# A change to a kernel

A Trainium2 kernel in raw Bass. Each change is traced through the code before it is run; then its result is given, and at the end why.

## The inputs

The reference program's inputs, by name, type and shape:

~~~text
L0_attn_x: float32 [8, 512, 128]
L0_attn_w_qkv: float32 [384, 128]
L0_attn_w_proj: float32 [128, 128]
L0_attn_b_proj: float32 [128]
L0_ffn_gamma: float32 [128]
L0_ffn_beta: float32 [128]
L0_ffn_Wg: float32 [8, 128]
L0_ffn_W1: float32 [8, 128, 512]
L0_ffn_b1: float32 [8, 512]
L0_ffn_W2: float32 [8, 512, 128]
L0_ffn_b2: float32 [8, 128]
L0_c: float32 [8, 128]
L0_wmod: float32 [128, 768]
L1_attn_Wq: float32 [128, 128]
L1_attn_bq: float32 [128]
L1_attn_Wk: float32 [128, 128]
L1_attn_bk: float32 [128]
L1_attn_Wv: float32 [128, 1024]
L1_attn_bv: float32 [1024]
L1_attn_gamma: float32 [128]
L1_attn_beta: float32 [128]
L1_ffn_gate_w: float32 [8, 128]
L1_ffn_expert_w: float32 [8, 128, 128]
L1_c: float32 [8, 128]
L1_wmod: float32 [128, 768]
~~~

## The kernel

This version passes the check below. Parts that the changes do not touch are left out, as marked.

~~~python
import concourse.bass as bass
from concourse import mybir
from contextlib import ExitStack
f32 = mybir.dt.float32
bf16 = mybir.dt.bfloat16
ALU = mybir.AluOpType
ACT = mybir.ActivationFunctionType
AX = mybir.AxisListType
P = 128
B, S, D = 8, 512, 128
PAIRS = B // 2
NT = 2 * S // P
# ... lines 13 to 15 left out
E = 8
F = 512
FC = F // P
H0, DH0 = 16, 8
H1, DH1 = 8, 16
KX = DH0 * H0 + H0
# ... lines 22 to 28 stand in the diff
    def loop(self, i, stage):
        self.base += self.n
        self.i, self.stage, self.per, self.n = i, stage, STEPS[stage], 0
    def end(self, turns):
        assert self.n == self.per, (self.stage, self.n, "steps in a turn, not", self.per)
        self.base, self.i, self.n = self.base + turns * self.per, None, 0
    def count(self, ins):
        ins.then_inc(self.sem, 1)
        self.n += 1
    def wait(self, back=0):
        if self.i is None:
            self.eng.wait_ge(self.sem, self.base + self.n - back)
        else:
            self.eng.wait_ge(self.sem, self.i * self.per + (self.base + self.n - back))
    def link(self, ins):
        self.count(ins)
        self.wait()
def build(nc, io, out):
    ctx = ExitStack()
    with ctx:
        ctx.enter_context(nc.allow_non_contiguous_dma(reason="small weights, laid out by columns once"))
        def sb(name, shape, dt=f32):
            return ctx.enter_context(nc.sbuf_tensor(name, shape, dt))
        def sem(name):
            return ctx.enter_context(nc.semaphore(name))
        X = sb("X", [P, PAIRS * NT, D])
        modb = sb("modb", [P, 2, PAIRS, 6, D])
        gbias = sb("gbias", [P, PAIRS, D])
        identf = sb("identf", [P, P])
# ... lines 58 to 63 left out
        expT = sb("expT", [P, E, D])
        wgT = sb("wgT", [P, E])
# ... lines 66 to 75 stand in the diff
        gam1 = sb("gam1", [P, 1])
        bet1 = sb("bet1", [P, 1])
        wqkv1 = sb("wqkv1", [P, 3, D])
        bqkv1 = sb("bqkv1", [P, 3, D])
        Hb = sb("Hb", [P, NT, D])
        Zb = sb("Zb", [P, NT, D])
        xT = sb("xT", [P, NT * P])
        st = sb("st", [P, NT, 6])
        mom = sb("mom", [P, NT, 2])
# ... lines 85 to 88 left out
        rstd = sb("rstd", [P, NT])
        A1 = sb("A1", [P, 16384])
        A2 = sb("A2", [P, 6144])
        PS = ctx.enter_context(nc.psum_tensor("PS", [P, 8, 512], f32))
        PSf = PS[:, :, :].rearrange("p b n -> p (b n)")
# ... lines 94 to 100 stand in the diff
        a2 = A2[:, :]
        wv_raw = a1[:, 0:8 * D].rearrange("p (o j) -> p o j", j=8)
        bv_raw = a1[:, 8 * D:16 * D].rearrange("p (o j) -> p o j", j=8)
        wmod = a1[:, 16 * D:28 * D].rearrange("p (l n) -> p l n", l=2)
# ... lines 105 to 107 left out
        def modrow(blk, pair, j):
            return modb[:, blk, pair, j, :].unsqueeze(1).broadcast_to([P, NT, D])
        def tiles(buf, pair):
            return buf[:, bass.ds(pair * NT, NT), :]
        s_silu, s_mod, s_modc, s_wT, s_wTc, s_wx = (sem(n) for n in (
            "silu_exp", "mod_in_psum", "mod_copied", "weights_transposed", "weights_copied", "weights_in_place"))
# ... lines 114 to 122 stand in the diff
                                    "qk", "v", "term1", "rest", "terms", "scores", "maxsplit", "maxT", "scoresT",
                                    "probs", "pv", "out", "outT", "x"))
        c_free = [sem(f"c_banks{k}_free") for k in range(2)]
        t_out = [sem(f"c_terms_out{k}") for k in range(2)]
        s_in = [sem(f"c_stacks_in{k}") for k in range(2)]
        m_in = [sem(f"c_max_in{k}") for k in range(2)]
        k_in = sem("c_pattern_in")
        split = [nc.dram_tensor(f"split{k}", [2, 3, P, S], bf16, kind="Internal").ap() for k in range(2)]
        d_h, d_tr, d_hT, d_lg, d_mm, d_sel, d_x, d_out = (
            sem("d_" + n) for n in ("h", "tr", "hT", "logits", "expert", "selected", "x", "out"))
        def stats_and_normalise(v, own, src, dst, turn, done=None):
            for t in range(NT):
                last = nc.vector.bn_stats(st[:, t, :], src(t))
            last.then_inc(stats_ready, 1)
            v.wait_ge(rstd_ready, turn)
            for t in range(NT):
                last = nc.vector.tensor_scalar(dst[:, t, :], src(t), mom[:, t, 0:1], rstd[:, t:t + 1],
                                               ALU.subtract, ALU.mult)
            if done is None:
                own.link(last)
            else:
                last.then_inc(done, 1)
        def moments(p, own, turn):
            tt = nc.gpsimd.tensor_tensor
            p.wait_ge(stats_ready, turn)
            own.count(tt(mom[:, :, :], st[:, :, 1:3], st[:, :, 4:6], ALU.add))
            own.link(tt(dm[:, :], st[:, :, 1], st[:, :, 4], ALU.subtract))
            own.count(tt(mom[:, :, :], mom[:, :, :], scales[:, :, :], ALU.mult))
            own.link(tt(dm[:, :], dm[:, :], half[:, :], ALU.mult))
            own.link(tt(dm[:, :], dm[:, :], dm[:, :], ALU.mult))
            own.link(tt(dm[:, :], dm[:, :], mom[:, :, 1], ALU.add))
            own.link(tt(dm[:, :], dm[:, :], epst[:, :], ALU.add))
            tt(rstd[:, :], dm[:, :], mhalf[:, :], ALU.pow).then_inc(rstd_ready, 1)
        NORMS = {"A": 1, "B": 2, "C": 2, "D": 1}
        NB = {"A": 0}
# ... lines 158 to 172 left out
        oa, o = take(a1, 2 * S, o)
        oaT, o = take(a1, 2 * S, o)
        k_e, k_r, phik, oa = (x.rearrange("p (b c d) -> p b c d", b=2, c=NC) for x in (k_e, k_r, phik, oa))
        vx = vx.rearrange("p (b c d) -> p b c d", b=2, c=NC)
# ... lines 177 to 201 stand in the diff
        kst = [w2f[:, 2048:4096].bitcast(bf16).rearrange("p (h n) -> p h n", h=H1), kst12[:, 0], kst12[:, 1]]
        terms = [m0f.bitcast(bf16)[:, 3072 * k:3072 * (k + 1)].rearrange("p (t j n) -> p t j n", t=2, j=3)
                 for k in range(2)]
        rest = w1f[:, 0:1024].rearrange("p (t n) -> p t n", t=2)
# ... lines 206 to 211 stand in the diff
        mT = sb("mT", [12, 2, S], bf16)
# ... lines 213 to 216 left out
        dm2 = sb("dm2", [P, 1])
# ... lines 218 to 223 stand in the diff
            if k < HEADS:
                ITEMS.append(("s1", k // H1, k % H1))
            if 0 <= k - LAG < HEADS:
                ITEMS.append(("s2", (k - LAG) // H1, (k - LAG) % H1))
# ... lines 228 to 433 left out
        def stage_c_tensor(pe):
# ... lines 435 to 437 left out
            for at, (kind, b, h, n, u) in enumerate(schedule()):
# ... lines 439 to 505 left out
                if kind == "fin":
                    pe.wait_ge(c_ot, 4 * (b + 1))
                    for g in range(2):
                        ps = take(g)
# ... lines 510 to 513 left out
        def transpose_tiles(pe, src, done):
            for t in range(NT):
                last = nc.tensor.transpose(bank(t // 4)[:, P * (t % 4):P * (t % 4) + P], src[:, t, :], identf[:, :])
                if t % 4 == 3:
                    last.then_inc(done, 1)
        @block.sync
        def _(eng):
            eng.dma_start(cT[:, 0, :], io["L0_c"].rearrange("b d -> d b")).then_inc(ld["c"], 16)
            eng.dma_start(cT[:, 1, :], io["L1_c"].rearrange("b d -> d b")).then_inc(ld["c"], 16)
            eng.dma_start(wmod[:, 0, :], io["L0_wmod"]).then_inc(ld["mod"], 16)
            eng.dma_start(wmod[:, 1, :], io["L1_wmod"]).then_inc(ld["mod"], 16)
            for b in range(B):
                eng.dma_start(X[QL * (b % 2):QL * (b % 2 + 1), NT * (b // 2):NT * (b // 2 + 1), :],
                              io["L0_attn_x"][b].rearrange("(h q) d -> q h d", q=QL)).then_inc(ld["x"], 16)
# ... lines 528 to 538 stand in the diff
                for bb in range(2):
                    eng.dma_start(out[2 * pair + bb].rearrange("(h q) d -> q h d", q=QL),
                                  X[QL * bb:QL * (bb + 1), NT * pair:NT * (pair + 1), :]).then_inc(d_out, 16)
            eng.wait_ge(d_out, 16 * B)
        @block.gpsimd
        def _(p):
            own = Own(p, own_p)
            nc.gpsimd.memset(identf[:, :], 0.0).then_inc(own_p, 1)
# ... lines 547 to 558 left out
            for m in (identf, identb):
                own.count(nc.gpsimd.affine_select(out=m[:, :], in_=m[:, :], compare_op=ALU.not_equal, fill=1.0,
                                                  base=0, pattern=[[-1, P]], channel_multiplier=1))
            own.count(nc.gpsimd.tensor_copy(prio[:, :], cwide[:, 0, 0, 0:E].bitcast(mybir.dt.int32)))
            for c0, cols in ((0, [[-DH0, H0], [0, DH0]]), (D, [[-DH0, H0]])):
                part = blockmask[:, c0:c0 + (D if c0 == 0 else H0)]
                own.wait()
                own.count(nc.gpsimd.affine_select(out=part, in_=part, compare_op=ALU.is_ge, fill=0.0, base=0,
                                                  pattern=cols, channel_multiplier=1))
                own.wait()
                own.count(nc.gpsimd.affine_select(out=part, in_=part, compare_op=ALU.is_ge, fill=0.0, base=DH0 - 1,
# ... lines 570 to 575 stand in the diff
                                                  fill=-1.0, base=-4 * i, pattern=[[-1, 4], [0, S]],
                                                  channel_multiplier=1))
            own.wait()
            nc.gpsimd.memset(rstd[:, :], 0.0).then_inc(consts, 1)
# ... lines 580 to 585 stand in the diff
                with p.Fori(0, PAIRS) as i:
                    own.loop(i, "P" + stage)
                    for j in range(k):
                        moments(p, own, i * k + (NB[stage] + j + 1))
                own.end(PAIRS)
        @block.scalar
        def _(a):
            a.dma_start(wqkv_raw, io["L0_attn_w_qkv"].rearrange("(t p) d -> p t d", p=P)).then_inc(ld["w0"], 16)
            a.dma_start(wproj_raw, io["L0_attn_w_proj"]).then_inc(ld["w0"], 16)
            a.dma_start(exp_raw, io["L1_ffn_expert_w"].rearrange("e f h -> f e h")).then_inc(ld["w0"], 16)
            a.dma_start(bproj[:, :], io["L0_attn_b_proj"].unsqueeze(0).broadcast_to([P, D])).then_inc(ld["bc"], 16)
# ... lines 597 to 613 left out
            with a.Fori(0, PAIRS) as i:
# ... lines 615 to 623 left out
                for bb in range(2):
                    a.wait_ge(a_kv, i * 2 + (bb + 1))
                    kv = bank(4 + 2 * bb, 2).rearrange("p (c n) -> p c n", c=NC)
                    nc.scalar.activation(k_e[:, bb], kv[:, :, 0:D], ACT.Exp)
                    nc.scalar.activation(k_r[:, bb], kv[:, :, 0:D], ACT.Relu)
                    nc.scalar.copy(vx[:, bb, :, 0:D], kv[:, :, D:2 * D]).then_inc(a_act, 1)
                for bb in range(2):
# ... lines 631 to 658 stand in the diff
                    a.wait_ge(d_tr, i * 2 + (j + 1))
                    nc.scalar.copy(xT[:, 512 * j:512 * j + 512], bank(j)).then_inc(d_hT, 1)
        @block.vector
        def _(v):
# ... lines 663 to 667 left out
            v.wait_ge(consts, 1)
# ... lines 669 to 701 left out
            for i in range(PAIRS):
# ... lines 703 to 731 left out
                nc.vector.tensor_tensor(Zb[:, :, :], bank(2, 2).rearrange("p (t d) -> p t d", t=NT),
# ... lines 733 to 802 stand in the diff
                own.loop(i, "D")
                xt = tiles(X, i)
                g = gw
                stats_and_normalise(v, own, lambda t: X[:, i * NT + t, :], Zb, i + (NB["D"] + 1))
                own.link(nc.vector.tensor_tensor(Zb[:, :, :], Zb[:, :, :], modrow(1, i, 4), ALU.mult))
                nc.vector.tensor_tensor(Hb[:, :, :], Zb[:, :, :], modrow(1, i, 3), ALU.add).then_inc(d_h, 1)
                v.wait_ge(d_h, i + 1)
                v.wait_ge(d_lg, i + 1)
                lg = bank(2)[:, 0:NT * E].rearrange("p (t e) -> p t e", t=NT)
# ... lines 812 to 814 left out
                own.link(nc.vector.tensor_reduce(g["m1"], g["w"], axis=AX.X, op=ALU.max))
                own.link(nc.vector.tensor_tensor(g["oh1"], g["w"], over_experts(g["m1"]), ALU.is_equal))
# ... lines 817 to 833 left out
        def _(pe):
# ... lines 835 to 855 left out
            for i in range(PAIRS):
# ... lines 857 to 889 left out
                for t in range(NT):
                    last = nc.tensor.matmul(bank(2 + t // 4)[:, D * (t % 4):D * (t % 4) + D], oaT[:, P * t:P * t + P], wprojT,
# ... lines 892 to 953 stand in the diff
                transpose_tiles(pe, Hb, d_tr)
# ... lines 955 to 976 left out
    arrays, io = {}, {}
# ... lines 978 to 980 left out
        io[name] = nc.dram_tensor(f"in_{name}_dram", a.shape, _mybir.dt.from_np(a.dtype), kind="ExternalInput").ap()
# ... lines 982 to 985 left out
~~~

## The check

Each version is built for the chip and then run in the instruction-level simulator with its race detector on. The run must end, and the outputs must be finite and agree with the reference within bounds. A version can fail by a data race, a semaphore race, a deadlock, NaN or inf, wrong values, a read of memory that it has not written, or a refusal by the build. The simulator fills memory that was never written with NaN and refuses most reads of bytes that still belong to an earlier tile. The race detector takes semaphore waits and drains, with what follows from them, as order. Queue order serves between TensorE's matmuls and transposes, except in the row-tile case below; on another engine it does not order a compute instruction's write after an earlier compute instruction's read, whatever the distance. It also counts as data races, when nothing orders them, two engines on one PSUM bank and 32-partition quadrant, reads included; two matmuls from different row tiles of one tiling mode into one bank and quadrant; and two Pool instructions in which different Q7 cores both read or both write the same 16 partitions, the cores being counted from each operand's start partition. A wait on an engine's compute instruction covers its earlier compute instructions. Most reads of SBUF or PSUM bytes last written under another tensor's name are refused, padding included.

## Change 1, to the kernel above

~~~diff
--- before.py
+++ after.py
@@ -22,7 +22,11 @@
 KS = 6 * DH1
 KM = KS + 12
 LAG = 6
-STEPS = {"D": 72, "PA": 7, "PB": 14, "PD": 7}
+TILES = 2 * NT + E - 1
+TG = (TILES + 3) // 4
+WR = 4
+WROW = F + FC * D + FC
+STEPS = {"D": 72, "PA": 7, "PD": 7}
 class Own:
     def __init__(self, eng, sem):
         self.eng, self.sem, self.base, self.n, self.i, self.per = eng, sem, 0, 0, None, 0
@@ -66,10 +70,7 @@
         gateT = sb("gateT", [P, E])
         cT = sb("cT", [P, 2, B])
         cs = sb("cs", [P, 2, B])
-        W1 = sb("W1", [P, E, F])
-        W2 = sb("W2", [P, E, FC, D])
-        b1c = sb("b1c", [P, E, FC])
-        b2r = sb("b2r", [E, D])
+        wbuf = sb("wbuf", [P, 8192])
         bproj = sb("bproj", [P, D])
         gam0 = sb("gam0", [P, 1])
         bet0 = sb("bet0", [P, 1])
@@ -94,7 +95,7 @@
         def bank(b, n=1):
             return PSf[:, 512 * b:512 * (b + n)]
         own_v, own_p, own_a = sem("own_v"), sem("own_p"), sem("own_a")
-        ld = {k: sem("ld_" + k) for k in ("c", "mod", "x", "w0", "wg", "moe", "w1", "v", "bc", "d")}
+        ld = {k: sem("ld_" + k) for k in ("c", "mod", "x", "w0", "wg", "w1", "v", "bc", "d", "wd")}
         consts = sem("consts")
         stats_ready, rstd_ready = sem("stats_ready"), sem("rstd_ready")
         a1 = A1[:, :]
@@ -114,9 +115,16 @@
         a_h, a_tr, a_hT, a_q, a_kv, a_act, a_phi, a_kvx, a_kvb, a_num, a_o, a_oT, a_oTs, a_pr, a_ga = (
             sem("a_" + n) for n in ("h", "tr", "hT", "q", "kv", "act", "phi", "kvx", "kvb", "num", "o", "oT", "oTs",
                                     "proj", "gated"))
-        b_z, b_tr, b_xT, b_lg, b_l, b_e, b_g, b_gT, b_gTs, b_b2, b_mm, b_ge, b_y, b_ac, b_ac0 = (
-            sem("b_" + n) for n in ("z", "tr", "xT", "logits", "shifted", "exp", "gates", "gT", "gTs",
-                                    "b2", "hidden", "gelu", "y", "acc", "acc_begun"))
+        (b_n2, b_h, b_z, b_tr, b_lg, b_l, b_mask, b_rank, b_et, b_pos, b_xt, b_xe, b_mm, b_ge, b_y, b_ye, b_cb,
+         ga_in, zx) = (
+            sem("b_" + n) for n in ("first_norm", "modulated", "z", "tr", "logits", "shifted", "mask", "ranks",
+                                    "tile_experts", "slots", "slots_turned", "slots_scaled", "hidden", "gelu", "y", "y_read",
+                                    "combined", "gathered", "slots_zeroed"))
+        b_free = [sem(f"b_banks{k}_free") for k in range(2)]
+        sc_out = [sem(f"b_scattered{k}") for k in range(2)]
+        ys_out = [sem(f"b_y_stored{k}") for k in range(2)]
+        x_in = [sem(f"b_slots_in{k}") for k in range(3)]
+        w_in = [sem(f"b_weights_in{k}") for k in range(4)]
         (c_ready, c_n2, c_h, c_z, c_tr, c_bq, c_bqs, c_wq, c_qk, c_v, c_t1, c_rest, c_T, c_s1, c_mx, c_mt, c_s2, c_p,
          c_pv, c_ot, c_fT, c_x) = (
             sem("c_" + n) for n in ("ready", "first_norm", "modulated", "z", "tr", "bias_turned", "bias", "wq_in_place",
@@ -177,25 +185,49 @@
         kvb = kvb.rearrange("p (b n) -> p b n", b=2)
         rden = rden.rearrange("p (b c h) -> p b c h", b=2, c=NC)
         xTb = xT[:, :].rearrange("p (b n) -> p b n", b=2)
-        hid = a1[:, 0:2 * FC * 512].rearrange("p (r f n) -> p r f n", r=2, f=FC)
-        acc = a1[:, 4096:4096 + NT * D].rearrange("p (t d) -> p t d", t=NT)
-        gb_ = 4096 + NT * D
+        hs = a1[:, 0:1024].rearrange("p (r f n) -> p r f n", r=2, f=FC)
+        xq = a1[:, 1024:2048].rearrange("p (r n) -> p r n", r=2)
+        ys = a1[:, 2048:3072].rearrange("p (r t d) -> p r t d", r=2, d=D)
+        xg = a1[:, 3072:3072 + 24 * D].rearrange("p (t d) -> p t d", d=D)
+        yt = a1[:, 6144:8192].rearrange("p (k t d) -> p k t d", k=2, d=D)
+        gb_ = 9728
         gw = {}
-        for k in ("l", "p", "w", "oh1", "oh2", "p2", "g"):
+        for k in ("l", "p", "w", "oh1", "oh2", "p2"):
             gw[k] = a1[:, gb_:gb_ + NT * E].rearrange("p (t e) -> p t e", t=NT)
             gb_ += NT * E
-        for k in ("m", "s", "t1", "t2", "m1", "den", "rd", "c1", "c2"):
+        for k in ("m", "s", "t1", "t2", "m1", "den", "rd"):
             gw[k] = a1[:, gb_:gb_ + NT]
             gb_ += NT
-        gates = [gw["g"], a1[:, 13312:13312 + NT * E].rearrange("p (t e) -> p t e", t=NT)]
-        xTs = [xT[:, :], a1[:, 12288:12288 + NT * P]]
-        gTs = a1[0:E, gb_:gb_ + NT * P]
+        def small(n, *shape):
+            nonlocal gb_
+            gb_ += n
+            names = "abc"[:len(shape)]
+            x = a1[:, gb_ - n:gb_]
+            return x.rearrange("p (%s) -> p %s" % (" ".join(names), " ".join(names)), **dict(zip(names, shape))) \
+                if len(shape) > 1 else x
+        mask = small((NT + 1) * E, NT + 1, E)
+        cc = small(4 * NT, 2, 2, NT)
+        sq, pm = small(E * E, E, E), small(NT * E, NT, E)
+        tl, st8, en = small(E), small(E), small(E)
+        ex, ef = small(TILES * (E - 1), TILES, E - 1), small(TILES)
+        posf = small(2 * NT, 2, NT)
+        posi = [small(2 * NT, 2, NT).bitcast(mybir.dt.int32) for _ in range(2)]
+        et = [small(TILES).bitcast(mybir.dt.int32) for _ in range(2)]
+        hb = [Hb[:, :, :], small(NT * D, NT, D)]
+        z2 = [small(NT * D, NT, D) for _ in range(2)]
+        wst = wbuf[:, 0:WR * WROW].rearrange("p (r n) -> p r n", r=WR)
+        upper, ones = small(P), small(P)
+        before, thr = small(E * E, E, E), small(24)
+        b2s = small(WR * D, WR, D)
+        assert gb_ <= 16384
+        wd = nc.dram_tensor("experts_by_row", [E, P, WROW], f32, kind="Internal").ap()
+        xs = [nc.dram_tensor(f"slots_in{k}", [TILES * P, D], f32, kind="Internal").ap() for k in range(2)]
+        yd = [nc.dram_tensor(f"slots_out{k}", [TILES * P, D], f32, kind="Internal").ap() for k in range(2)]
         probs = a1.rearrange("p (r h c n) -> p r h c n", r=2, h=4, c=NC)
         def over_experts(x):
             return x.unsqueeze(2).broadcast_to([P, NT, E])
         prio_b = prio[:, :].unsqueeze(1).broadcast_to([P, NT, E])
-        w1f = W1[:, :, :].rearrange("p e f -> p (e f)")
-        w2f = W2[:, :, :, :].rearrange("p e c d -> p (e c d)")
+        w1f, w2f = wbuf[:, 0:4096], wbuf[:, 4096:8192]
         m0f = modb[:, 0].rearrange("p r j d -> p (r j d)")
         kst12 = sb("kst12", [P, 2, H1, S], bf16)
         qst = [a2.bitcast(bf16)[:, H1 * S * k:H1 * S * (k + 1)].rearrange("p (h n) -> p h n", h=H1) for k in range(3)]
@@ -206,6 +238,7 @@
         vv = w1f[:, 1024:4096].rearrange("p (b c h k) -> p b c h k", b=3, c=NC, h=H1)
         OT = w2f[:, 0:2048].rearrange("p (g r b q) -> p g r b q", g=2, r=8, b=2)
         Fb = wa[:, :, :]
+        zero = kst12[:, 1, 0, 0:2 * D].bitcast(f32)
         mxs = sb("mxs", [P, 2, NC, 4])
         mxr = sb("mxr", [P, NC, 4])
         mxt = sb("mxt", [P, 2, NC, 12], bf16)
@@ -218,6 +251,294 @@
         rd1 = bqkv1[:, 0, 0:64].rearrange("p (g r h) -> p g r h", g=2, r=8)
         def psb(b):
             return bank(b).bitcast(bf16)
+        ITEMS_B = []
+        def route(i, kinds):
+            ITEMS_B.extend((kind, i, 0) for kind in kinds)
+        route(0, ("n1", "n2", "n3", "n4", "tr", "lg", "rank", "sc", "xl"))
+        ITEMS_B.append(("xt", 0, 0))
+        AT = {2: ("n1",), 5: ("n2",), 7: ("n3",), 9: ("n4",), 11: ("tr",), 13: ("lg",), 16: ("rank",), 18: ("sc",),
+              20: ("xl",)}
+        for i in range(PAIRS + 1):
+            for T in range(TILES):
+                if i < PAIRS:
+                    ITEMS_B.append(("e", i, T))
+                    if T % 4 == 2 and T // 4 + 1 < TG:
+                        ITEMS_B.append(("xt", i, T // 4 + 1))
+                    if i + 1 < PAIRS and T == TILES - 1:
+                        ITEMS_B.append(("xt", i + 1, 0))
+                if i and T == 1:
+                    ITEMS_B.append(("ga", i - 1, 0))
+                if i and T == 4:
+                    ITEMS_B.append(("cb", i - 1, 0))
+                if i + 1 < PAIRS:
+                    route(i + 1, AT.get(T, ()))
+        TURN_B = {"n1": 1, "n2": 1, "n3": 2, "n4": 2}
+        RING_B = ("tr", "lg", "rank")
+        use_b, u = {}, 0
+        for item in ITEMS_B:
+            use_b[item] = u
+            u += item[0] in RING_B
+        def pair_b(u):
+            return bank(2 * (u % 2), 2)
+        def b_emptied(eng, kind, i):
+            u = use_b[kind, i, 0]
+            eng.wait_ge(b_free[u % 2], u // 2 + 1)
+        def group_end(T):
+            return T % 4 == 3 or T == TILES - 1
+        def stage_b_sync(eng):
+            regs = {}
+            def weights(n):
+                i, T = divmod(n, TILES)
+                if T == 0:
+                    eng.wait_ge(b_et, i + 1)
+                if n >= WR:
+                    eng.wait_ge(b_y, n - WR + 1)
+                e = eng.value_load(et[i % 2][0:1, T:T + 1], min_val=0, max_val=E - 1)
+                eng.dma_start(wst[:, n % WR, :], wd[bass.ds(e, 1)].rearrange("e p n -> p (e n)")).then_inc(w_in[n % WR], 16)
+                eng.dma_start(b2s[0:1, n % WR, :], io["L0_ffn_b2"][bass.ds(e, 1)]).then_inc(w_in[n % WR], 16)
+            eng.wait_ge(ld["wd"], 16 * (1 + FC + FC))
+            for kind, i, T in ITEMS_B:
+                n, q = TILES * i + T, TG * i + T // 4
+                if kind == "xl":
+                    if i == 0:
+                        for k in range(WR - 1):
+                            weights(k)
+                    eng.wait_ge(sc_out[i % 2], 256 * (i // 2 + 1))
+                    for j in range(3):
+                        lo, hi = 8 * j, min(8 * j + 8, TILES)
+                        if i:
+                            eng.wait_ge(b_xt, TG * (i - 1) + 2 * j + 2)
+                        eng.dma_start(xg[:, lo:hi, :], xs[i % 2][P * lo:P * hi].rearrange("(t p) d -> p t d", p=P))\
+                            .then_inc(x_in[j], 16)
+                if kind == "e":
+                    if n + WR - 1 < TILES * PAIRS:
+                        weights(n + WR - 1)
+                    if T >= 2 and group_end(T - 2) or T == TILES - 1:
+                        for k in [T - 2] * group_end(T - 2) + [T] * (T == TILES - 1):
+                            q = TG * i + k // 4
+                            lo, hi = P * (k // 4 * 4), P * (k + 1)
+                            eng.wait_ge(b_ye, q + 1)
+                            eng.dma_start(yd[i % 2][lo:hi].rearrange("(t p) d -> p t d", p=P),
+                                          ys[:, q % 2, 0:(hi - lo) // P, :]).then_inc(ys_out[q % 2], 16)
+        def stage_b_gpsimd(p, own):
+            turn = NB["B"]
+            for kind, i, T in ITEMS_B:
+                if kind == "n1" or kind == "n3":
+                    moments(p, own, NB["B"] + 2 * i + TURN_B[kind])
+                if kind == "n2":
+                    p.wait_ge(b_n2, i + 1)
+                    own.link(nc.gpsimd.tensor_tensor(Zb[:, :, :], Zb[:, :, :], modrow(0, i, 4), ALU.mult))
+                    if i >= 2:
+                        p.wait_ge(b_cb, i - 1)
+                    nc.gpsimd.tensor_tensor(hb[i % 2], Zb[:, :, :], modrow(0, i, 3), ALU.add).then_inc(b_h, 1)
+                if kind == "sc":
+                    p.wait_ge(b_pos, i + 1)
+                    p.wait_ge(b_z, i + 1)
+                    if i == 0:
+                        p.wait_ge(zx, 32)
+                    for k in range(2):
+                        for t in range(NT):
+                            nc.gpsimd.indirect_dma_start(
+                                xs[i % 2], bass.IndirectOffsetOnAxis(ap=posi[i % 2][:, k, t:t + 1], axis=0),
+                                z2[i % 2][:, t, :], None).then_inc(sc_out[i % 2], 16)
+                if kind == "ga":
+                    for k in range(2):
+                        p.wait_ge(ys_out[k], 16 * 3 * (i + 1))
+                    if i:
+                        p.wait_ge(b_cb, i)
+                    for k in range(2):
+                        for t in range(NT):
+                            nc.gpsimd.indirect_dma_start(
+                                yt[:, k, t, :], None, yd[i % 2],
+                                bass.IndirectOffsetOnAxis(ap=posi[i % 2][:, k, t:t + 1], axis=0)).then_inc(ga_in, 16)
+        def stage_b_scalar(a):
+            for kind, i, T in ITEMS_B:
+                n, q, u = TILES * i + T, TG * i + T // 4, use_b[kind, i, T]
+                if kind == "tr":
+                    a.wait_ge(b_tr, i + 1)
+                    for j in range(2):
+                        last = nc.scalar.activation(xT[:, 512 * j:512 * j + 512], pair_b(u)[:, 512 * j:512 * j + 512],
+                                                    ACT.Identity, bias=bet0[:, :], scale=gam0[:, :])
+                    last.then_inc(b_free[u % 2], 1)
+                if kind == "lg":
+                    a.wait_ge(b_l, i + 1)
+                    nc.scalar.activation(gw["p"], gw["l"], ACT.Exp).then_inc(b_free[u % 2], 1)
+                if kind == "xt":
+                    q = TG * i + T
+                    w = P * min(4, TILES - 4 * T)
+                    a.wait_ge(b_xt, q + 1)
+                    if q >= 2:
+                        a.wait_ge(b_mm, TILES * ((q - 2) // TG) + min(4 * ((q - 2) % TG) + 4, TILES))
+                    nc.scalar.activation(xq[:, q % 2, 0:w], bank(4)[:, 0:w], ACT.Identity, bias=bet0[:, :],
+                                         scale=gam0[:, :]).then_inc(b_xe, 1)
+                if kind == "e":
+                    a.wait_ge(b_mm, n + 1)
+                    if n >= 2:
+                        a.wait_ge(b_y, n - 1)
+                    for fc in range(FC):
+                        last = nc.scalar.activation(hs[:, n % 2, fc, :], bank(5 + n % 2)[:, P * fc:P * fc + P],
+                                                    ACT.Gelu_apprx_tanh, bias=wst[:, n % WR, 2 * F + fc:2 * F + fc + 1])
+                    last.then_inc(b_ge, 1)
+                    for k in [T - 1] * (T > 0 and group_end(T - 1)) + [T] * (T == TILES - 1):
+                        q = TG * i + k // 4
+                        w = P * (k % 4 + 1)
+                        a.wait_ge(b_y, TILES * i + k + 1)
+                        if q >= 2:
+                            a.wait_ge(ys_out[q % 2], 16 * (q // 2))
+                        nc.scalar.copy(ys[:, q % 2, 0:k % 4 + 1, :], bank(7)[:, 0:w].rearrange("p (t d) -> p t d", d=D))\
+                            .then_inc(b_ye, 1)
+        def stage_b_vector(v, own):
+            for kind, i, T in ITEMS_B:
+                u = use_b[kind, i, T]
+                h, z, g = hb[i % 2], z2[i % 2], gw
+                if kind == "n1":
+                    for t in range(NT):
+                        last = nc.vector.bn_stats(st[:, t, :], X[:, i * NT + t, :])
+                    last.then_inc(stats_ready, 1)
+                if kind == "n2":
+                    v.wait_ge(rstd_ready, NB["B"] + 2 * i + 1)
+                    if i:
+                        v.wait_ge(b_h, i)
+                    for t in range(NT):
+                        last = nc.vector.tensor_scalar(Zb[:, t, :], X[:, i * NT + t, :], mom[:, t, 0:1],
+                                                       rstd[:, t:t + 1], ALU.subtract, ALU.mult)
+                    last.then_inc(b_n2, 1)
+                if kind == "n3":
+                    v.wait_ge(b_h, i + 1)
+                    for t in range(NT):
+                        last = nc.vector.bn_stats(st[:, t, :], h[:, t, :])
+                    last.then_inc(stats_ready, 1)
+                if kind == "n4":
+                    v.wait_ge(rstd_ready, NB["B"] + 2 * i + 2)
+                    if i >= 2:
+                        v.wait_ge(sc_out[i % 2], 256 * (i // 2))
+                    for t in range(NT):
+                        last = nc.vector.tensor_scalar(z[:, t, :], h[:, t, :], mom[:, t, 0:1],
+                                                       rstd[:, t:t + 1], ALU.subtract, ALU.mult)
+                    last.then_inc(b_z, 1)
+                if kind == "lg":
+                    v.wait_ge(b_lg, i + 1)
+                    lg = pair_b(u)[:, 0:NT * E].rearrange("p (t e) -> p t e", t=NT)
+                    own.link(nc.vector.tensor_reduce(g["m"], lg, axis=AX.X, op=ALU.max))
+                    nc.vector.tensor_tensor(g["l"], lg, over_experts(g["m"]), ALU.subtract).then_inc(b_l, 1)
+                    b_emptied(v, "lg", i)
+                    own.link(nc.vector.tensor_reduce(g["s"], g["p"], axis=AX.X, op=ALU.add))
+                    own.link(nc.vector.reciprocal(g["s"], g["s"]))
+                    own.link(nc.vector.tensor_tensor(g["p"], g["p"], over_experts(g["s"]), ALU.mult))
+                    def first_of_largest(p, t, oh):
+                        own.link(nc.vector.tensor_reduce(g[t], g[p], axis=AX.X, op=ALU.max))
+                        own.link(nc.vector.tensor_tensor(g["w"], g[p], over_experts(g[t]), ALU.is_ge))
+                        own.link(nc.vector.tensor_tensor(g["w"], g["w"], prio_b, ALU.mult))
+                        own.link(nc.vector.tensor_reduce(g["m1"], g["w"], axis=AX.X, op=ALU.max))
+                        own.link(nc.vector.tensor_tensor(g[oh], g["w"], over_experts(g["m1"]), ALU.is_equal))
+                    first_of_largest("p", "t1", "oh1")
+                    own.link(nc.vector.scalar_tensor_tensor(out=g["p2"], in0=g["oh1"], scalar=-4.0, in1=g["p"],
+                                                            op0=ALU.mult, op1=ALU.add))
+                    first_of_largest("p2", "t2", "oh2")
+                    nc.vector.tensor_tensor(mask[:, 0:NT, :], g["oh1"], g["oh2"], ALU.add).then_inc(b_mask, 1)
+                    own.link(nc.vector.scalar_tensor_tensor(out=g["den"], in0=g["t1"], scalar=1e-9, in1=g["t2"],
+                                                            op0=ALU.add, op1=ALU.add))
+                    own.link(nc.vector.reciprocal(g["rd"], g["den"]))
+                    own.count(nc.vector.tensor_tensor(cc[:, i % 2, 0, :], g["t1"], g["rd"], ALU.mult))
+                    own.link(nc.vector.tensor_tensor(cc[:, i % 2, 1, :], g["t2"], g["rd"], ALU.mult))
+                if kind == "rank":
+                    v.wait_ge(b_rank, i + 1)
+                    R = pair_b(u)[:, 0:(NT + 1) * E].rearrange("p (t e) -> p t e", e=E)
+                    own.link(nc.vector.tensor_tensor(sq[:, :, :], R[:, NT, :].unsqueeze(2).broadcast_to([P, E, 8]),
+                                                     thr[:, 0:8].unsqueeze(1).broadcast_to([P, E, 8]), ALU.is_gt))
+                    own.link(nc.vector.tensor_reduce(tl[:, :], sq[:, :, :], axis=AX.X, op=ALU.add))
+                    own.link(nc.vector.tensor_tensor(sq[:, :, :], tl[:, :].unsqueeze(1).broadcast_to([P, E, E]),
+                                                     before, ALU.mult))
+                    own.link(nc.vector.tensor_reduce(st8[:, :], sq[:, :, :], axis=AX.X, op=ALU.add))
+                    nc.vector.tensor_tensor(pm[:, :, :], R[:, 0:NT, :], st8[:, :].unsqueeze(1).broadcast_to([P, NT, E]),
+                                            ALU.add).then_inc(b_free[u % 2], 1)
+                    own.link(nc.vector.scalar_tensor_tensor(out=en[:, :], in0=tl[:, :], scalar=float(P), in1=st8[:, :],
+                                                            op0=ALU.mult, op1=ALU.add))
+                    own.link(nc.vector.tensor_tensor(
+                        ex[:, :, :], thr[:, 0:TILES].unsqueeze(2).broadcast_to([P, TILES, E - 1]),
+                        en[:, 0:E - 1].unsqueeze(1).broadcast_to([P, TILES, E - 1]), ALU.is_ge))
+                    own.link(nc.vector.tensor_reduce(ef[:, :], ex[:, :, :], axis=AX.X, op=ALU.add))
+                    if i >= 2:
+                        v.wait_ge(w_in[(TILES * (i - 1) - 1) % WR], 32 * ((TILES * (i - 1) - 1) // WR + 1))
+                    nc.vector.tensor_copy(et[i % 2], ef[:, :]).then_inc(b_et, 1)
+                    v.wait_ge(b_free[u % 2], u // 2 + 1)
+                    for k, oh in enumerate(("oh1", "oh2")):
+                        own.link(nc.vector.tensor_tensor(g["w"], pm[:, :, :], g[oh], ALU.mult))
+                        own.link(nc.vector.tensor_reduce(posf[:, k, :], g["w"], axis=AX.X, op=ALU.add))
+                    if i >= 2:
+                        v.wait_ge(ga_in, 256 * (i - 1))
+                    nc.vector.tensor_copy(posi[i % 2], posf[:, :, :]).then_inc(b_pos, 1)
+                if kind == "cb":
+                    xt = tiles(X, i)
+                    v.wait_ge(ga_in, 256 * (i + 1))
+                    for t in range(NT):
+                        own.count(nc.vector.scalar_tensor_tensor(out=yt[:, 0, t, :], in0=yt[:, 0, t, :],
+                                                                 scalar=cc[:, i % 2, 0, t:t + 1], in1=h[:, t, :],
+                                                                 op0=ALU.mult, op1=ALU.add))
+                    for t in range(NT):
+                        own.wait(NT - 1)
+                        own.count(nc.vector.scalar_tensor_tensor(out=yt[:, 0, t, :], in0=yt[:, 1, t, :],
+                                                                 scalar=cc[:, i % 2, 1, t:t + 1], in1=yt[:, 0, t, :],
+                                                                 op0=ALU.mult, op1=ALU.add))
+                    own.wait()
+                    own.link(nc.vector.tensor_tensor(yt[:, 0], yt[:, 0], modrow(0, i, 5), ALU.mult))
+                    nc.vector.tensor_tensor(xt, xt, yt[:, 0], ALU.add).then_inc(b_cb, 1)
+                    v.wait_ge(b_cb, i + 1)
+        def stage_b_tensor(pe):
+            for kind, i, T in ITEMS_B:
+                n, q, u = TILES * i + T, TG * i + T // 4, use_b[kind, i, T]
+                ps = pair_b(u)
+                if kind in RING_B and u >= 2:
+                    pe.wait_ge(b_free[u % 2], u // 2)
+                if kind == "tr":
+                    pe.wait_ge(b_z, i + 1)
+                    for t in range(NT):
+                        last = nc.tensor.transpose(ps[:, P * t:P * t + P], z2[i % 2][:, t, :], identf[:, :])
+                    last.then_inc(b_tr, 1)
+                if kind == "lg":
+                    b_emptied(pe, "tr", i)
+                    for t in range(NT):
+                        last = nc.tensor.matmul(ps[:, E * t:E * t + E], xT[:, P * t:P * t + P], wgT[:, :],
+                                                start=True, stop=True)
+                    last.then_inc(b_lg, 1)
+                if kind == "rank":
+                    pe.wait_ge(b_mask, i + 1)
+                    nc.tensor.matmul(ps[:, 0:(NT + 1) * E], upper, mask[:, :, :].rearrange("p t e -> p (t e)"),
+                                     start=True, stop=False)
+                    for t in range(NT):
+                        last = nc.tensor.matmul(
+                            ps[:, E * (t + 1):E * (NT + 1)].rearrange("p (t e) -> p t e", e=E), ones,
+                            mask[:, t, :].unsqueeze(1).broadcast_to([P, NT - t, E]), start=False, stop=(t == NT - 1))
+                    last.then_inc(b_rank, 1)
+                if kind == "xt":
+                    q = TG * i + T
+                    if T % 2 == 0:
+                        pe.wait_ge(x_in[T // 2], 16 * (i + 1))
+                    if q:
+                        pe.wait_ge(b_xe, q)
+                    for t in range(min(4, TILES - 4 * T)):
+                        last = nc.tensor.transpose(bank(4)[:, P * t:P * t + P], xg[:, 4 * T + t, :], identf[:, :])
+                    last.then_inc(b_xt, 1)
+                if kind == "e":
+                    if T % 4 == 0:
+                        pe.wait_ge(b_xe, q + 1)
+                    pe.wait_ge(w_in[n % WR], 32 * (n // WR + 1))
+                    if n >= 2:
+                        pe.wait_ge(b_ge, n - 1)
+                    for fc in range(FC):
+                        last = nc.tensor.matmul(bank(5 + n % 2)[:, P * fc:P * fc + P], wst[:, n % WR, P * fc:P * fc + P],
+                                                xq[:, q % 2, P * (T % 4):P * (T % 4) + P], start=True, stop=True)
+                    last.then_inc(b_mm, 1)
+                    for k in [T - 1] * (T > 0) + [T] * (T == TILES - 1):
+                        m, y = TILES * i + k, bank(7)[:, P * (k % 4):P * (k % 4) + P]
+                        if k % 4 == 0 and TG * i + k // 4:
+                            pe.wait_ge(b_ye, TG * i + k // 4)
+                        pe.wait_ge(b_ge, m + 1)
+                        nc.tensor.matmul(y, ones[0:1, :], b2s[0:1, m % WR, :], start=True, stop=False)
+                        for fc in range(FC):
+                            last = nc.tensor.matmul(y, hs[:, m % 2, fc, :], wst[:, m % WR, F + D * fc:F + D * fc + D],
+                                                    start=False, stop=(fc == FC - 1))
+                        last.then_inc(b_y, 1)
         HEADS, GROUPS = B * H1, 2 * B
         ITEMS = [(kind, 0, 0) for kind in ("n1", "n2", "n3", "n4", "tr", "p1")]
         for k in range(4 * GROUPS + 11 + LAG):
@@ -528,11 +849,17 @@
             eng.dma_start(a1[:, 8 * D:16 * D], io["L1_attn_bv"].unsqueeze(0).broadcast_to([P, 8 * D]))\
                .then_inc(ld["v"], 16)
             eng.dma_start(a1[:, 0:8 * D], io["L1_attn_Wv"]).then_inc(ld["v"], 16)
-            eng.dma_start(W1[:, :, :], io["L0_ffn_W1"].rearrange("e d f -> d e f")).then_inc(ld["moe"], 16)
-            eng.dma_start(W2[:, :, :, :], io["L0_ffn_W2"].rearrange("e (c p) d -> p e c d", p=P))\
-               .then_inc(ld["moe"], 16)
-            eng.dma_start(b2r[:, :], io["L0_ffn_b2"]).then_inc(ld["moe"], 16)
-            eng.dma_start(b1c[:, :, :], io["L0_ffn_b1"].rearrange("e (c p) -> p e c", p=P)).then_inc(ld["moe"], 16)
+            eng.dma_start(wd[:, :, 0:F], io["L0_ffn_W1"]).then_inc(ld["wd"], 16)
+            for c in range(FC):
+                eng.dma_start(wd[:, :, F + D * c:F + D * c + D], io["L0_ffn_W2"][:, P * c:P * c + P, :])\
+                   .then_inc(ld["wd"], 16)
+                eng.dma_start(wd[:, :, F + FC * D + c:F + FC * D + c + 1],
+                              io["L0_ffn_b1"][:, P * c:P * c + P].unsqueeze(2)).then_inc(ld["wd"], 16)
+            eng.wait_ge(consts, 1)
+            for k in range(2):
+                eng.dma_start(xs[k].rearrange("(t p) d -> p t d", p=P),
+                              zero[:, :].unsqueeze(1).broadcast_to([P, TILES, D])).then_inc(zx, 16)
+            stage_b_sync(eng)
             stage_c_sync(eng)
             for pair in range(PAIRS):
                 eng.wait_ge(d_x, pair + 1)
@@ -570,6 +897,17 @@
                                                   pattern=[[-s, n] for s, n in cols], channel_multiplier=-1))
             own.wait()
             own.count(nc.gpsimd.memset(kpat, 0.0))
+            own.count(nc.gpsimd.memset(zero, 0.0))
+            own.count(nc.gpsimd.memset(ones, 1.0))
+            own.count(nc.gpsimd.memset(upper, 1.0))
+            own.count(nc.gpsimd.memset(before, float(P)))
+            own.count(nc.gpsimd.iota(thr.bitcast(mybir.dt.int32), [[P, 24]], base=0, channel_multiplier=0))
+            own.wait()
+            own.count(nc.gpsimd.affine_select(out=upper, in_=upper, compare_op=ALU.is_gt, fill=0.0, base=0,
+                                              pattern=[[1, P]], channel_multiplier=-1))
+            own.count(nc.gpsimd.affine_select(out=before, in_=before, compare_op=ALU.is_gt, fill=0.0,
+                                              base=0, pattern=[[1, E], [-1, E]], channel_multiplier=0))
+            own.count(nc.gpsimd.tensor_copy(thr, thr.bitcast(mybir.dt.int32)))
             for i in range(3):
                 own.wait()
                 own.count(nc.gpsimd.affine_select(out=kpat, in_=kpat, compare_op=ALU.not_equal,
@@ -580,6 +918,9 @@
             p.wait_ge(consts, 1)
             for stage in "ABCD":
                 k = NORMS[stage]
+                if stage == "B":
+                    stage_b_gpsimd(p, own)
+                    continue
                 if stage == "C":
                     stage_c_gpsimd(p, own)
                     continue
@@ -631,28 +972,7 @@
                     a.wait_ge(a_oT, i * 2 + (bb + 1))
                     nc.scalar.copy(oaT.rearrange("p (t b q) -> p b t q", b=2, t=NT)[:, bb],
                                    bank(bb).rearrange("p (t q) -> p t q", t=NT)).then_inc(a_oTs, 1)
-            def scale_b(i):
-                for j in range(2):
-                    a.wait_ge(b_tr, i * 2 + (j + 1))
-                    nc.scalar.activation(xTs[i % 2][:, 512 * j:512 * j + 512], bank(j), ACT.Identity,
-                                         bias=bet0[:, :], scale=gam0[:, :]).then_inc(b_xT, 1)
-            def exp_b(i):
-                a.wait_ge(b_l, i + 1)
-                nc.scalar.activation(gw["p"], gw["l"], ACT.Exp).then_inc(b_e, 1)
-            scale_b(0)
-            exp_b(0)
-            for i in range(PAIRS):
-                for n in range(2 * E):
-                    if i + 1 < PAIRS and n == 8:
-                        scale_b(i + 1)
-                    if i + 1 < PAIRS and n == 12:
-                        exp_b(i + 1)
-                    for fc in range(FC):
-                        a.wait_ge(b_mm, i * 64 + (4 * n + fc + 1))
-                        if fc == 0 and n >= 2:
-                            a.wait_ge(b_y, i * 16 + (n - 1))
-                        nc.scalar.activation(hid[:, n % 2, fc, :], bank(4 + fc), ACT.Gelu_apprx_tanh,
-                                             bias=b1c[:, n % E, fc:fc + 1]).then_inc(b_ge, 1)
+            stage_b_scalar(a)
             stage_c_scalar(a)
             with a.Fori(0, PAIRS) as i:
                 for j in range(2):
@@ -733,70 +1053,8 @@
                                         modrow(0, i, 2), ALU.mult).then_inc(a_ga, 1)
                 v.wait_ge(a_ga, i + 1)
                 own.link(nc.vector.tensor_tensor(xt, xt, Zb[:, :, :], ALU.add))
-            def norms_b(i):
-                xt = tiles(X, i)
-                stats_and_normalise(v, own, lambda t: X[:, i * NT + t, :], Zb, i * 2 + (NB["B"] + 1))
-                own.link(nc.vector.tensor_tensor(Zb[:, :, :], Zb[:, :, :], modrow(0, i, 4), ALU.mult))
-                own.link(nc.vector.tensor_tensor(Hb[:, :, :], Zb[:, :, :], modrow(0, i, 3), ALU.add))
-                own.link(nc.vector.tensor_tensor(Zb[:, :, :], Hb[:, :, :], modrow(0, i, 5), ALU.mult))
-                own.link(nc.vector.tensor_tensor(xt, xt, Zb[:, :, :], ALU.add))
-                stats_and_normalise(v, own, lambda t: Hb[:, t, :], Zb, i * 2 + (NB["B"] + 2), b_z)
-            def gates_b(i):
-                g = dict(gw, g=gates[i % 2])
-                v.wait_ge(b_lg, i + 1)
-                lg = bank(0)[:, 0:NT * E].rearrange("p (t e) -> p t e", t=NT)
-                own.link(nc.vector.tensor_reduce(g["m"], lg, axis=AX.X, op=ALU.max))
-                nc.vector.tensor_tensor(g["l"], lg, over_experts(g["m"]), ALU.subtract).then_inc(b_l, 1)
-                v.wait_ge(b_e, i + 1)
-                own.link(nc.vector.tensor_reduce(g["s"], g["p"], axis=AX.X, op=ALU.add))
-                own.link(nc.vector.reciprocal(g["s"], g["s"]))
-                own.link(nc.vector.tensor_tensor(g["p"], g["p"], over_experts(g["s"]), ALU.mult))
-                def first_of_largest(p, t, oh):
-                    own.link(nc.vector.tensor_reduce(g[t], g[p], axis=AX.X, op=ALU.max))
-                    own.link(nc.vector.tensor_tensor(g["w"], g[p], over_experts(g[t]), ALU.is_ge))
-                    own.link(nc.vector.tensor_tensor(g["w"], g["w"], prio_b, ALU.mult))
-                    own.link(nc.vector.tensor_reduce(g["m1"], g["w"], axis=AX.X, op=ALU.max))
-                    own.link(nc.vector.tensor_tensor(g[oh], g["w"], over_experts(g["m1"]), ALU.is_equal))
-                first_of_largest("p", "t1", "oh1")
-                own.link(nc.vector.scalar_tensor_tensor(out=g["p2"], in0=g["oh1"], scalar=-4.0, in1=g["p"],
-                                                        op0=ALU.mult, op1=ALU.add))
-                first_of_largest("p2", "t2", "oh2")
-                own.link(nc.vector.scalar_tensor_tensor(out=g["den"], in0=g["t1"], scalar=1e-9, in1=g["t2"],
-                                                        op0=ALU.add, op1=ALU.add))
-                own.link(nc.vector.reciprocal(g["rd"], g["den"]))
-                own.count(nc.vector.tensor_tensor(g["c1"], g["t1"], g["rd"], ALU.mult))
-                own.link(nc.vector.tensor_tensor(g["c2"], g["t2"], g["rd"], ALU.mult))
-                own.count(nc.vector.tensor_tensor(g["oh1"], g["oh1"], over_experts(g["c1"]), ALU.mult))
-                own.link(nc.vector.tensor_tensor(g["oh2"], g["oh2"], over_experts(g["c2"]), ALU.mult))
-                nc.vector.tensor_tensor(g["g"], g["oh1"], g["oh2"], ALU.add).then_inc(b_g, 1)
-            def turned_b(i):
-                v.wait_ge(b_gT, i + 1)
-                nc.vector.tensor_copy(gTs, bank(0, 2)[0:E, :]).then_inc(b_gTs, 1)
-            norms_b(0)
-            gates_b(0)
-            turned_b(0)
-            for i in range(PAIRS):
-                xt = tiles(X, i)
-                v.wait_ge(b_b2, i + 1)
-                nc.vector.tensor_copy(acc, bank(0, 2).rearrange("p (t d) -> p t d", t=NT)).then_inc(b_ac0, 1)
-                v.wait_ge(b_ac0, i + 1)
-                for n in range(2 * E):
-                    if i + 1 < PAIRS and n == 3:
-                        norms_b(i + 1)
-                    if i + 1 < PAIRS and n == 10:
-                        gates_b(i + 1)
-                    if i + 1 < PAIRS and n == 15:
-                        turned_b(i + 1)
-                    v.wait_ge(b_y, i * 16 + (n + 1))
-                    for t in range(4):
-                        tt = 4 * (n // E) + t
-                        last = nc.vector.scalar_tensor_tensor(
-                            out=acc[:, tt, :], in0=bank(2 + n % 2)[:, D * t:D * t + D],
-                            scalar=gates[i % 2][:, tt, n % E:n % E + 1], in1=acc[:, tt, :], op0=ALU.mult, op1=ALU.add)
-                    last.then_inc(b_ac, 1)
-                    v.wait_ge(b_ac, i * 16 + (n + 1))
-                own.link(nc.vector.tensor_tensor(acc, acc, modrow(0, i, 5), ALU.mult))
-                own.link(nc.vector.tensor_tensor(xt, xt, acc, ALU.add))
+            own.link(nc.vector.memset(mask[:, NT, :], 0.0))
+            stage_b_vector(v, own)
             stage_c_vector(v, own)
             v.wait_ge(c_x, PAIRS)
             with v.Fori(0, PAIRS) as i:
@@ -892,62 +1150,7 @@
                                             start=True, stop=True)
                 last.then_inc(a_pr, 1)
             pe.wait_ge(ld["wg"], 96)
-            pe.wait_ge(ld["moe"], 64)
-            def tokens_b(i):
-                pe.wait_ge(b_z, i + 1)
-                if i:
-                    pe.wait_ge(b_ac0, i)
-                transpose_tiles(pe, Zb, b_tr)
-            def logits_b(i):
-                pe.wait_ge(b_xT, i * 2 + 2)
-                for t in range(NT):
-                    last = nc.tensor.matmul(bank(0)[:, E * t:E * t + E], xTs[i % 2][:, P * t:P * t + P], wgT[:, :],
-                                            start=True, stop=True)
-                last.then_inc(b_lg, 1)
-            def gates_t(i):
-                pe.wait_ge(b_g, i + 1)
-                for t in range(NT):
-                    last = nc.tensor.transpose(bank(0, 2)[0:E, P * t:P * t + P], gates[i % 2][:, t, :], identf[:, :])
-                last.then_inc(b_gT, 1)
-            def bias_b(i):
-                pe.wait_ge(b_gTs, i + 1)
-                for t in range(NT):
-                    last = nc.tensor.matmul(bank(0, 2)[:, D * t:D * t + D], gTs[:, P * t:P * t + P], b2r[:, :],
-                                            start=True, stop=True)
-                last.then_inc(b_b2, 1)
-            tokens_b(0)
-            logits_b(0)
-            gates_t(0)
-            bias_b(0)
-            for i in range(PAIRS):
-                def hidden(n):
-                    for fc in range(FC):
-                        if n:
-                            pe.wait_ge(b_ge, i * 64 + (4 * (n - 1) + fc + 1))
-                        nc.tensor.matmul(bank(4 + fc), W1[:, n % E, P * fc:P * fc + P],
-                                         xTs[i % 2][:, 512 * (n // E):512 * (n // E) + 512], start=True, stop=True)\
-                            .then_inc(b_mm, 1)
-                def second(n):
-                    pe.wait_ge(b_ge, i * 64 + 4 * (n + 1))
-                    if i * 16 + n >= 2:
-                        pe.wait_ge(b_ac, i * 16 + (n - 1))
-                    for t in range(4):
-                        for fc in range(FC):
-                            last = nc.tensor.matmul(bank(2 + n % 2)[:, D * t:D * t + D],
-                                                    hid[:, n % 2, fc, P * t:P * t + P], W2[:, n % E, fc, :],
-                                                    start=(fc == 0), stop=(fc == FC - 1))
-                    last.then_inc(b_y, 1)
-                for n in range(2 * E):
-                    hidden(n)
-                    if n:
-                        second(n - 1)
-                    if i + 1 < PAIRS:
-                        for at, part in ((8, tokens_b), (10, logits_b), (14, gates_t)):
-                            if n == at:
-                                part(i + 1)
-                second(2 * E - 1)
-                if i + 1 < PAIRS:
-                    bias_b(i + 1)
+            stage_b_tensor(pe)
             stage_c_tensor(pe)
             with pe.Fori(0, PAIRS) as i:
                 pe.wait_ge(d_h, i + 1)
~~~

### Trace

1. Hunks in order.
 - Constants: TILES=23, TG=6, WR=4, WROW=512+512+4=1028. "PB" leaves STEPS.
 - W1, W2, b1c and b2r go; `wbuf` [P,8192] arrives. ld "moe" becomes "wd". The b_ semaphores are replaced.
 - The a1 views are laid out anew, with DRAM tensors wd, xs[2] and yd[2]; `zero` lies in kst12.
 - ITEMS_B and five stage_b functions cover banks 0-3 (ring), 4 (turned slots), 5-6 (hidden) and 7 (y).
 - Sync fills wd and zeroes xs. Pool builds constants. The old stage B bodies go.

2. Space. From gb_=9728: six gate views 10112, seven small 10168, mask 10240, cc 10272, sq and pm 10400, tl/st8/en 10424, ex and ef 10608, posf 10624, posi 10656, et 10702, hb[1] 11726, z2 13774, upper/ones 14030, before 14094, thr 14118, b2s 14630. This is below 16384. The fixed views end at 8192. wst takes 4112 of 8192. SBUF use shrinks. Do the Pool constants at 13774-14118 survive stage A? The `take(a1, ...)` extents are left out; the printed views are about 1024 each and give no overlap. mask's zero column is written after stage A by a linked memset.

3. Are wd and xs written before they are read? ld["wd"] gets 1+4+4=9 DMAs, 144, and the wait is `16 * (1 + FC + FC)`=144. The columns 0-511, 512-1023 and 1024-1027 fill WROW. xs takes `zero` after consts, and consts follows `own.wait()`. Pool waits zx 32 before the first scatter. Pad rows hold zeros or finite older tokens, which are never gathered.

4. Routing arithmetic. `upper` keeps j-p>0, so the first matmul gives an exclusive prefix over partitions. The `ones` matmuls add tile t's total to columns t+1..8, so R[:,8] holds counts. The first has start=True over all 72 columns and the rest accumulate in the same bank. tl counts thr (0,128,..,896) below the count, which is a ceiling up to 8 tiles; top-2 gives at most 1024 tokens per expert. Ceilings total at most 16+7=23. `before[a,b]`=128 for b<a, giving starts. ex counts ends <=128T over seven experts, so e is at most 7. Slots are unique, so no scatter repeats a row.

5. Result algebra. The old code gives x+h·m5+acc·m5. The new one forms c1·y1+h, adds c2·y2, multiplies by m5 and adds x. Bias b2 enters each y through `ones[0:1]`, weighted by c1 and c2 as before. The gelu bias column 2F+fc=1024+fc is where b1 was stored. Values agree.

6. Weight ring. weights(4) waits b_y>=1, so slot 0's tile is finished, its gelu bias read included. Each w_in gets two DMAs, 32 per use. n=22: w_in[2] needs 32·6=192, from n=2,6,..,22. weights(26) waits b_y>=23, so it cannot fill that count early. et at i=2 waits that same 192, which comes after sync's last value_load of pair 0. Closed.

7. Does sync stall? At e(0,20) weights(23) waits b_et>=2 and b_y>=20. rank(1) stands at T=16 on PE and vector, and y(19) is issued inside PE's e(0,20), whose weights were issued at e(0,17). xl(1) follows and waits b_xt 2,4,6; xt(0,5) stands at T=18. PE then needs x_in[0]>=32 only at T=22. There is no cycle.

8. y stores. Groups end at 3,7,..,19,22. PE at k%4==0 waits b_ye, so scalar's read of bank 7 is over. Scalar's copy q=2 waits ys_out[0]>=16, q=5 waits 32, q=6 waits 48, so one store per semaphore is in flight. Stores for q=0 go out at T=5, q=4 at T=21, q=5 at T=22 with three tiles. The gather waits 48·(i+1) on both. That is exact.

9. Hidden ring. PE e(n) waits b_ge>=n-1 for bank 5+n%2; scalar waits b_y>=n-1 for hs. xq at q=2 waits b_mm 4, q=6 waits 20, q=7 waits 23, and each lets the slot's last matmul finish. Bank 4 waits b_xe>=q. A start=True in bank 7 clears bits but not data, and the other slices' groups are already finished. The K=1 and K=128 matmuls both start at row 0, so they are not two distinct row tiles.

10. Banks 0-3. Uses are tr 3i, lg 3i+1, rank 3i+2. PE waits b_free[u%2]>=u//2 before each, so increments by scalar and vector on one semaphore are ordered. lg's release comes from the Exp after b_l, hence after vector's PSUM reads. The pm instruction is rank's last PSUM read, and its release is waited before pm is used.

11. DRAM and buffer reuse. sc(2) writes xs[0] after b_pos(3); rank(2) waits ga_in>=256, so pair 0's gathers, stores, transposes and loads are done. yd[0] and posi[0] close on the same wait. z2 waits sc_out; hb[0] at pair 2 waits b_cb>=1; yt waits b_cb>=i; cc is rewritten at T=13, after cb at T=4. Zb at n2 waits b_h>=i.

12. Same-engine hazards. In cb, `own.wait(NT - 1)` with N counted waits N-7 and so on, just the matching first product. ef and posf are read by unlinked copies, and later linked vector steps cover them before the next pair. In n2, Pool links the product before the sum. moments keep turns 2i+1 and 2i+2 in order.

13. Legality. Pool touches only SBUF. Vector takes one PSUM input each. No cast happens in a sync DMA. value_load runs 92 times, each new (`regs` is unused); whether the builder frees registers is not printed, and the Trainium skill does not say. `"e p n -> p (e n)"` merges a size-1 dim. Omitted stage D lines might use gw["c1"]; nothing printed shows it.

14. Weighing. No printed line gives a race, cycle or wrong value. The riskiest access is the scatter into the reused xs and yd rows, closed by `v.wait_ge(ga_in, 256 * (i - 1))`. The remaining risk is a builder refusal over registers, or stage A reaching the constants. The forecast is a pass.

Verdict before the run: it passes the check (chance of passing: 71 in 100).

### Result

The version passed the check. It also gave the right result on a Trainium2 chip.

## Why change 1 passed

A near version failed with a data race:

~~~text
RaceCondition: Single-core race (core 0)
WRITE(Hb) without proper synchronization with prior op READ(Hb) which is DVE instruction #336, but this WRITE is only synchronized with DVE instructions through #335.
Prior Instruction I-4988 : DVE TensorScalarPtr wait:S[b_gathered]>=256 out=[dt.float32@A1_set+6144:[[16384, 128], [1, 128]]] in=[dt.float32@A1_set+6144:[[16384, 128], [1, 128]], dt.float32@A1_set+10240:[[16384, 128], [1, 1]], dt.float32@Hb_set:[[1024, 128], [1, 128]]] op0=AluOpType.mult reverse0=False op1=AluOpType.add reverse1=False apply_transpose=False is_tensor_scalar_addr=False is_scalar_tensor_tensor=True is_tensor_tensor_scan=False negate_second_output=False  update:S[own_v]++1
[cut]
~~~

From that version to this one:

~~~diff
--- before.py
+++ after.py
@@ -257,5 +257,5 @@
         route(0, ("n1", "n2", "n3", "n4", "tr", "lg", "rank", "sc", "xl"))
         ITEMS_B.append(("xt", 0, 0))
-        AT = {1: ("n1",), 4: ("n2",), 7: ("n3",), 9: ("n4",), 11: ("tr",), 13: ("lg",), 16: ("rank",), 18: ("sc",),
+        AT = {2: ("n1",), 5: ("n2",), 7: ("n3",), 9: ("n4",), 11: ("tr",), 13: ("lg",), 16: ("rank",), 18: ("sc",),
               20: ("xl",)}
         for i in range(PAIRS + 1):
@@ -267,7 +267,7 @@
                     if i + 1 < PAIRS and T == TILES - 1:
                         ITEMS_B.append(("xt", i + 1, 0))
-                if i and T == 2:
+                if i and T == 1:
                     ITEMS_B.append(("ga", i - 1, 0))
-                if i and T == 6:
+                if i and T == 4:
                     ITEMS_B.append(("cb", i - 1, 0))
                 if i + 1 < PAIRS:
@@ -329,4 +329,6 @@
                     p.wait_ge(b_n2, i + 1)
                     own.link(nc.gpsimd.tensor_tensor(Zb[:, :, :], Zb[:, :, :], modrow(0, i, 4), ALU.mult))
+                    if i >= 2:
+                        p.wait_ge(b_cb, i - 1)
                     nc.gpsimd.tensor_tensor(hb[i % 2], Zb[:, :, :], modrow(0, i, 3), ALU.add).then_inc(b_h, 1)
                 if kind == "sc":
~~~

The place most easily broken is the reuse of `hb[0]`, which is `Hb`. Pool's sum for pair 2 writes it, while `cb` of pair 0 still has to read it as `in1=h[:, t, :]`.

In the near version, `n2` of pair 2 stood at T=4 and `cb` of pair 0 at T=6. Pool waited only for `b_n2`, whose increment comes before `cb` in the Vector queue. The message fits: the write to `Hb` was ordered through DVE #335, while the read is #336, a scalar_tensor_tensor behind `S[b_gathered]>=256` with `Hb_set` as its last input.

The passing version closes this in two ways. `cb` moves to T=4 and `n2` to T=5, so the Vector instruction that raises `b_n2` follows `cb`; by the stated check, a wait on an engine's compute instruction covers its earlier compute instructions. Pool also executes `p.wait_ge(b_cb, i - 1)` before the sum: value 1 at pair 2 and 2 at pair 3. `b_cb` rises on the last add of `cb`. Either protection alone appears enough; neither was run alone. The deciding rule, from the message, is that a write on another engine needs a wait that covers the earlier read.

The trace in hindsight. The forecast was right. Step 11 decided this buffer: "hb[0] at pair 2 waits b_cb>=1" is exactly the line added since the near version. It did not mention that `b_n2` now covers `cb` as well. Step 14 ranked the scatter into `xs` and `yd` as riskiest. Its wording is loose: the scatter writes only `xs`, and `yd` is written by the stores in `stage_b_sync`. The reuse of both also closes, by `ga_in` at 256 for pair 2. Step 2 on the stage A `take` extents, and step 13 on registers for 92 `value_load` calls and on stage D's use of `gw["c1"]`, rested on left-out lines or unprinted builder behaviour. The pass settles the build doubts for this version, and the check and chip run showed no harm from the layout.

To carry over. When a pipelined schedule computes a later pair into an alternating buffer, find the last reader of the earlier pair and check that the writer's wait covers it: raised by that reader, by a compute instruction behind it on the same engine if the reader is compute too, or by something that follows from a wait on one of these or from a drain. A wait on the producer of the new input covers that reader only if the reader was issued before it.
